# A change to a kernel

A Trainium2 kernel in raw Bass. Each change is traced through the code before it is run; then its result is given, and at the end why.

## The inputs

From the reference program:

~~~python
kernel_name = 'mk_vit_tower_d1_tok_img1024_r4_b50127'
~~~

The reference program's inputs, by name, type and shape:

~~~text
x: float32 [64, 3, 96, 96]
L0_tok_W: float32 [256, 768]
L0_tok_b: float32 [256]
L0_tok_class_token: float32 [1, 1, 256]
L0_tok_pos_embedding: float32 [1, 37, 256]
L0_attn_Wq: float32 [256, 256]
L0_attn_bq: float32 [256]
L0_attn_Wk: float32 [256, 256]
L0_attn_bk: float32 [256]
L0_attn_Wv: float32 [256, 256]
L0_attn_bv: float32 [256]
L0_attn_Wo: float32 [256, 256]
L0_attn_bo: float32 [256]
L0_attn_R: float32 [16, 16]
L0_ffn_rms_w: float32 [256]
L0_ffn_gate_w: float32 [8, 256]
L0_ffn_W1: float32 [8, 256, 1024]
L0_ffn_b1: float32 [8, 1024]
L0_ffn_W2: float32 [8, 1024, 256]
L0_ffn_b2: float32 [8, 256]
~~~

## The kernel

This version passes the check below. Parts that the changes do not touch are left out, as marked.

~~~python
from contextlib import ExitStack
import concourse.bass as bass
from concourse import mybir
F32 = mybir.dt.float32
F32R = mybir.dt.float32r
I32 = mybir.dt.int32
ALU = mybir.AluOpType
ACT = mybir.ActivationFunctionType
AX = mybir.AxisListType
P = 128
IMGS, N = 64, 37
T = IMGS * N
NT = -(-T // P)
D = 256
KD = D // P
PIX = 768
KP = PIX // P
HD = 16
GI = 8
NG = IMGS // GI
GC = GI * N
SL = 64
NE, FF = 8, 1024
KF = FF // P
NS = (T + NE * (P - 1)) // P
LN_EPS, RMS_EPS, Z_EPS = 1e-5, 1e-6, 1e-8
KB = 1024
def pipeline(eng, n, skew, body, first=None, by=2, start=0):
    lo = first or (skew + 1 + by) // by * by
    hi = n // by * by
    for i in range(start, lo):
        body(i, i % by)
    with eng.Fori(lo // by, hi // by) as j:
        for u in range(by):
            body(by * j + u, u)
    for i in range(hi, n + skew):
        body(i, i % by)
def inside(i, n):
    return not isinstance(i, int) or 0 <= i < n
def after(eng, sem, count):
    if not isinstance(count, int) or count > 0:
        eng.wait_ge(sem, count)
def settle(eng, sem, count, settled, value):
    if not isinstance(count, int):
        eng.wait_ge(settled, value)
    eng.wait_ge(sem, count)
def vit_kernel(nc, xin, w_all, Rm, tok_b, cls_tok, pos, small_d, bo, W1, b1, W2, b2, consts, ids, out):
    with ExitStack() as ctx:
        def at(name, shape, dt, offset):
            return nc.alloc_sbuf_tensor_at(name, shape, dt, offset=offset)
        def sem(name):
            return ctx.enter_context(nc.semaphore(name))
        arena_bytes = 212832
        base = -(-nc.sbuf_base // 32) * 32
        ctx.enter_context(nc.sbuf_tensor("arena", [P, arena_bytes // 4], F32))
        class Region:
            def __init__(self, start, end):
                self.at, self.end = start, end
            def put(self, name, shape, dt):
                size = 4
                for s in shape[1:]:
                    size *= s
                size = -(-size // 32) * 32
                t = at(name, shape, dt, base + self.at)
                self.at += size
                assert self.at <= self.end, (name, self.at, self.end)
                return t
        EB = 4 * (KD * FF + KF * D)
        wff = at("wff", [P, NE, KD * FF + KF * D], F32, base)
        WEMB = KP * D
        WQKV = 3 * KD * D
        top0 = NE * EB
# ... lines 73 to 82 left out
        s_sb = mid.put("s_sb", [P, KD, GC], F32)
        late1 = Region(6 * EB, top0)
        w_raw = late1.put("w_raw", [P, WEMB + WQKV + KD * D], F32)
        x_lo = [late1.put(f"x_lo{p}", [P, KP, P], F32R) for p in range(2)]
# ... lines 87 to 90 left out
        tab_tmp = late1.put("tab_tmp", [P, D], F32R)
        late2 = Region(6 * EB, top0)
        outT = late2.put("outT", [P, KD, NT * P], F32)
        kv_sb = late2.put("kv_sb", [P, 2, 2, 4 * P], F32)
        vt = [late2.put("vt0", [P, KD, GI, SL], F32), vt1]
        top = Region(top0, arena_bytes)
        cst = top.put("cst", [P, 5 * P + 2], F32)
        ident, mask = cst[:, 0:P], cst[:, P:2 * P]
        upper, ones = cst[:, 2 * P:3 * P], cst[:, 3 * P:4 * P]
        iota = cst[:, 4 * P:5 * P]
        valid = cst[:, 5 * P:5 * P + 1]
        id1 = top.put("id1", [P, NT], F32)
        small = top.put("small", [P, (3 + 1 + NE) * KD], F32)
        b_c = small[:, 0:3 * KD].rearrange("p (a k) -> p a k", k=KD)
        rms_c = small[:, 3 * KD:4 * KD]
        gate_sb = small[:, 4 * KD:].rearrange("p (k e) -> p k e", k=KD)
        b1_c = top.put("b1_c", [P, NE, KF], F32)
        eps_ln = top.put("eps_ln", [P, 1], F32)
        eps_n = top.put("eps_n", [P, 1], F32)
        eps_z = top.put("eps_z", [P, 1], F32)
        gate_rms = top.put("gate_rms", [P, KD, NE], F32)
        upper_r = top.put("upper_r", [P, P], F32R)
        unit = top.put("unit", [P, NE * NT], F32)
        mr = top.put("mr", [P, NT, 2], F32)
        std = top.put("std", [P, 2], F32)
        rstd = top.put("rstd", [P, 2], F32)
        mvt = [top.put(f"mvt{p}", [P, 2], F32) for p in range(2)]
        bn = [top.put(f"bn{p}", [P, 6], F32) for p in range(2)]
        gidx = top.put("gidx", [P, NS], I32)
        sidx = top.put("sidx", [P, NS], I32)
        slot_score = top.put("slot_score", [P, NS], F32)
        gi = [top.put(f"gi{p}", [P, 1], I32) for p in range(2)]
        si = [top.put(f"si{p}", [P, 1], I32) for p in range(2)]
        spare = top.put("spare", [P, 1], F32)
        e_tile = top.put("e_tile", [P, NS], I32)
        t19_0 = top.put("t19_0", [P, NT], F32)
        t19_1 = top.put("t19_1", [P, NT], F32)
        t19_2 = top.put("t19_2", [P, NT], F32)
        h_start = top.at
        h_tok = top.put("h_tok", [P, NT, D], F32)
        bias_start = top.at
        w1_s = [top.put(f"w1_s{p}", [P, KD, FF], F32) for p in range(2)]
        top.at += NE // 2 * FF * 4
        b2_bc = top.put("b2_bc", [P, NE, D], F32)
        work_start = top.at
        ph2 = Region(bias_start, work_start)
        wq_hi = ph2.put("wq_hi", [P, 3, KD, D], F32R)
        wq_lo = ph2.put("wq_lo", [P, 3, KD, D], F32R)
        blk = ph2.put("blk", [P, P], F32)
        r_hi = ph2.put("r_hi", [P, P], F32R)
        r_lo = ph2.put("r_lo", [P, P], F32R)
        q_hi = ph2.put("q_hi", [P, KD, GC], F32R)
        q_lo = ph2.put("q_lo", [P, KD, GC], F32R)
        k_hi = ph2.put("k_hi", [P, KD, GC], F32R)
        k_lo = ph2.put("k_lo", [P, KD, GC], F32R)
        kp = [ph2.put(f"kp{p}", [P, KD, GI, SL], F32) for p in range(2)]
        s_q = ph2.put("s_q", [P, KD, GC], F32)
        work = Region(work_start, arena_bytes)
        wo_hi = work.put("wo_hi", [P, KD, D], F32R)
        wo_lo = work.put("wo_lo", [P, KD, D], F32R)
        bo_split = work.put("bo_split", [P, D], F32R)
        ones_r = work.put("ones_r", [P, P], F32R)
        work2 = Region(work.at, arena_bytes)
        rbd_raw = ph2.put("rbd_raw", [P, P], F32)
        bo_raw = work2.put("bo_raw", [P, D], F32)
# ... lines 156 to 158 left out
        s_k = ph2.put("s_k", [P, KD, GC], F32)
        work3 = Region(work.at, arena_bytes)
        oh = [(ph2 if p < 2 else work3).put(f"oh{p}", [P, KD, P], F32R) for p in range(4)]
        ol = [(ph2 if p < 2 else work3).put(f"ol{p}", [P, KD, P], F32R) for p in range(4)]
        late3 = Region(6 * EB + 4 * KD * NT * P, top0)
        g_tok = [late3.put(f"g_tok{p}", [P, D], F32) for p in range(2)]
        gT = [late3.put(f"gT{p}", [P, KD, P], F32) for p in range(2)]
        R = NE * NT
        rw = Region(work_start, arena_bytes)
        sp_hot = rw.put("sp_hot", [P, NT, P], F32R)
        rr = Region(h_start, bias_start)
        first_max = rw.put("first_max", [P, NE, NT], F32)
        onehot = rw.put("onehot", [P, NE, NT], F32R)
# ... lines 172 to 174 left out
        mx = rw.put("mx", [P, NT], F32)
        t19 = [t19_0, t19_1, t19_2] + [rw.put(f"t19_{i}", [P, NT], F32) for i in range(3, 6)]
        slot_i = rw.put("slot_i", [P, NT], I32)
        st_i = rw.put("st_i", [P, NT], I32)
        sp_i = rw.put("sp_i", [P, NT], I32)
        t8 = [rw.put(f"t8_{i}", [P, NE], F32) for i in range(6)]
        t8i = rw.put("t8i", [P, NE], I32)
        t26 = [rw.put(f"t26_{i}", [P, NS], F32) for i in range(3)]
        cmp26 = rw.put("cmp26", [P, NS, NE], F32)
        st_hot = rr.put("st_hot", [P, NT, NS], F32)
        sc_hi = rw.put("sc_hi", [P, NT], F32R)
        payload = rr.put("payload", [P, NT, 3, NS], F32R)
        ffn_a, ffn_b = Region(h_start, bias_start), Region(work_start, arena_bytes)
        act_f = [ffn_a.put(f"act_f{p}", [P, KF, P], F32) for p in range(2)]
        h2c = [ffn_a.put(f"h2c{p}", [P, D], F32) for p in range(2)]
        y_sb = ffn_a.put("y_sb", [P, D], F32)
        row = [ffn_b.put(f"row{p}", [P, D + 2], F32) for p in range(2)]
        x_sb = [ffn_b.put(f"x_sb{p}", [P, D], F32) for p in range(2)]
        xT = [ffn_b.put(f"xT{p}", [P, KD, P], F32) for p in range(2)]
        o_sb = [ffn_b.put(f"o_sb{p}", [P, D], F32) for p in range(2)]
        bank = [ctx.enter_context(nc.psum_tensor(f"bank{i}", [P, 2, 512], F32)) for i in range(4)]
        def bk(i):
            return bank[i // 2][:, i % 2, :]
        rows_d = nc.dram_tensor("rows_scratch", [NT * P, D + 2], F32).ap()
        out_rows = out.rearrange("b n d -> (b n) d")
        s = {}
        for name in (
            "w_in0 w_in1 w_rest_in tab_in cst_in zeroed w_emb_hi w_emb_lo w_hi w_split tab_sum tab_hi tab_lo tab_done blk_done rbd_zero r_in "
            "x_in0 x_in1 x_in2 x_in3 x_hi_ready x_lo_ready emb_half emb_mm h_ready bn_done var_ready std_ready rstd_ready xhat_ready "
            "xhat_T xn_hi_ready xn_lo_ready tail_zero bo_hi bo_ready "
            "v_mm q_mm k_mm v_ready q_hi_ready q_lo_ready sq_ready k_hi_ready k_lo_ready sk_ready fq_mm fk_mm "
            "qp_ready kp_ready pair_T pair_ready kv_mm kv_ready z_ready s_mm o_mm s_copied out_ready "
            "oh_ready ol_ready wo_mm h2_bn h2_mv h2_std h2_rstd h2_kept mr_saved g_ready h2_saved gate_done gT_mm gT_ready logits_mm "
            "rt rt_act rt_pe st_hot_ready hot_ready hot_mm payload_ready payload_pool gather_table tables "
            "wff_in bias_in "
            "gi_ready si_ready row_in0 row_in1 x_ready row_copied x_T xT_ready w1_a w1_b s1_mm pre_act act_ready s2_mm y_ready o_ready "
            "o_saved0 o_saved1"
        ).split():
            s[name] = sem(name)
        S = type("S", (), s)
        x_in = [S.x_in0, S.x_in1, S.x_in2, S.x_in3]
        row_in, o_saved = [S.row_in0, S.row_in1], [S.o_saved0, S.o_saved1]
        block = ctx.enter_context(nc.Block())
        PIECES = {NT - 3: 2, NT - 2: 0, NT - 1: 1, NT: 3}
        def piece(wq, wo, c):
            return wq[:, c, :, :].rearrange("p k d -> p (k d)") if c < 3 else wo[:].rearrange("p k d -> p (k d)")
        CST = 16 * 6
        WO_BANK = (0, 1, 5, 6)
        HB = KP // 2
        @block.sync
        def _(sp):
            def load_x(i, p):
                after(sp, S.x_lo_ready, 2 * (i - 3))
                sp.dma_start(x_raw[p][:], xin[bass.ds(i, 1)].rearrange("a p k t -> (a p) k t")
                             if not isinstance(i, int) else xin[i]).then_inc(x_in[p], 16)
            wh = HB * D
            sp.dma_start(w_raw[:, 0:wh], w_all[:, 0:wh]).then_inc(S.w_in0, 16)
            load_x(0, 0)
            sp.dma_start(w_raw[:, wh:WEMB], w_all[:, wh:WEMB]).then_inc(S.w_in1, 16)
            for o in (0, 64):
                sp.dma_start(tab_raw[o:o + N, :], pos[0]).then_inc(S.tab_in, 16)
                sp.dma_start(tab_add[o:o + 1, :], cls_tok[0]).then_inc(S.tab_in, 16)
                sp.dma_start(tab_add[o + 1:o + N, :], tok_b[None, :].broadcast_to([N - 1, D])).then_inc(S.tab_in, 16)
            load_x(1, 1)
            load_x(2, 2)
            sp.dma_start(cst[:], consts).then_inc(S.cst_in, 16)
            load_x(3, 3)
            sp.dma_start(small[:], small_d).then_inc(S.cst_in, 16)
            sp.dma_start(id1[:], ids).then_inc(S.cst_in, 16)
            sp.dma_start(b1_c[:], b1).then_inc(S.cst_in, 16)
            for o in (0, 64):
                sp.dma_start(bo_raw[o:o + 1, :], bo[None, :]).then_inc(S.cst_in, 16)
            sp.dma_start(w_raw[:, WEMB:], w_all[:, WEMB:]).then_inc(S.w_rest_in, 16)
            sp.wait_ge(S.rbd_zero, 1)
            for h in range(P // HD):
                sp.dma_start(rbd_raw[h * HD:(h + 1) * HD, h * HD:(h + 1) * HD], Rm).then_inc(S.r_in, 16)
            with sp.Fori(1, NT // 4) as j:
                for p in range(4):
                    load_x(4 * j + p, p)
            for i in range(NT // 4 * 4, NT):
                load_x(i, i % 4)
            def load_expert(e, done):
                sp.dma_start(wff[:, e, 0:KD * FF].rearrange("p (k f) -> p k f", k=KD),
                             W1[e].rearrange("(k p) f -> p k f", p=P)).then_inc(done, 16)
                sp.dma_start(wff[:, e, KD * FF:].rearrange("p (k d) -> p k d", k=KF),
                             W2[e].rearrange("(k p) d -> p k d", p=P)).then_inc(done, 16)
            sp.wait_ge(S.xn_lo_ready, NT)
            load_expert(0, S.wff_in)
            load_expert(1, S.wff_in)
            load_expert(5, S.wff_in)
            sp.wait_ge(S.out_ready, NG)
            for e in range(2, 5):
                load_expert(e, S.wff_in)
            for c in range(5):
                i, n = 4 * c, min(4, NT - 4 * c)
                sp.wait_ge(S.h2_kept, i + n)
                sp.dma_start(rows_d[i * P:(i + n) * P, 0:D].rearrange("(i p) d -> p i d", p=P),
                             h_tok[:, i:i + n, :]).then_inc(S.h2_saved, 16)
            sp.wait_ge(S.g_ready, NT)
            sp.dma_start(rows_d[:, D:].rearrange("(i p) d -> p i d", p=P), mr[:]).then_inc(S.mr_saved, 16)
            sp.dma_start(b2_bc[:], b2[None].broadcast_to([P, NE, D])).then_inc(S.bias_in, 16)
            sp.wait_ge(S.logits_mm, NT)
            for e in range(6, NE):
                load_expert(e, S.wff_in)
        @block.gpsimd
        def _(pool):
            nc.gpsimd.memset(rbd_raw[:], 0.0).then_inc(S.rbd_zero, 1)
            for p in range(2):
                nc.gpsimd.memset(kp[p][:, :, :, N:], 0.0).then_inc(S.zeroed, 1)
            nc.gpsimd.memset(vt[1][:, :, :, N:], 0.0).then_inc(S.zeroed, 1)
            nc.gpsimd.memset(eps_ln[:], LN_EPS).then_inc(S.zeroed, 1)
            nc.gpsimd.memset(eps_n[:], RMS_EPS * LN_EPS)
            nc.gpsimd.memset(spare[:], 0.0)
            nc.gpsimd.memset(unit[:], 1.0)
            nc.gpsimd.memset(eps_z[:], Z_EPS).then_inc(S.zeroed, 1)
            def body(i, p):
                for h in range(2):
                    settle(pool, S.x_hi_ready, 2 * i + h + 1, S.cst_in, CST)
                    after(pool, S.emb_mm if h else S.emb_half, i - 1)
                    ks = slice(h * HB, h * HB + HB)
                    nc.gpsimd.tensor_tensor(x_lo[p % 2][:, ks, :], x_raw[p][:, ks, :], x_hi[p % 2][:, ks, :].bitcast(F32),
                                            ALU.subtract).then_inc(S.x_lo_ready, 1)
            pipeline(pool, NT, 0, body, by=4)
            pool.wait_ge(S.xn_lo_ready, NT)
            nc.gpsimd.memset(vt[0][:, :, :, N:], 0.0).then_inc(S.tail_zero, 1)
            nc.gpsimd.memset(outT[:, :, T:], 0.0).then_inc(S.tail_zero, 1)
            def low_out(i, p):
                settle(pool, S.oh_ready, i + 1, S.cst_in, CST)
                after(pool, S.wo_mm, i - 3)
                nc.gpsimd.tensor_tensor(ol[p][:], outT[:, :, bass.ds(i * P, P)], oh[p][:].bitcast(F32),
                                        ALU.subtract).then_inc(S.ol_ready, 1)
            pipeline(pool, NT, 0, low_out, by=4)
            pool.wait_ge(S.st_hot_ready, 1)
            for c, val in ((0, id1[:]), (2, t19_2[:])):
                nc.gpsimd.tensor_tensor(payload[:, :, c, :], st_hot[:], val[:, :, None].broadcast_to([P, NT, NS]),
                                        ALU.mult).then_inc(S.payload_pool, 1)
            pool.wait_ge(S.h2_saved, 16 * 5)
            pool.wait_ge(S.mr_saved, 16)
            def gather(t, p):
                pool.wait_ge(S.gather_table, 1)
                after(pool, S.x_ready, t - 1)
                after(pool, S.row_copied, t - 1)
                after(pool, row_in[p], 16 * (t // 2))
                nc.gpsimd.tensor_copy(gi[p][:], gidx[:, bass.ds(t, 1)]).then_inc(S.gi_ready, 1)
                pool.wait_ge(S.gi_ready, t + 1)
                nc.gpsimd.tensor_tensor(spare[:], spare[:], spare[:], ALU.add)
                nc.gpsimd.indirect_dma_start(
                    row[p][:], None, rows_d, bass.IndirectOffsetOnAxis(ap=gi[p][:, 0:1], axis=0)
                ).then_inc(row_in[p], 16)
            def scatter(t, p):
                if isinstance(t, int):
                    pool.wait_ge(S.tables, 1)
                settle(pool, S.o_ready, t + 1, S.tables, 1)
                after(pool, o_saved[p], 16 * (t // 2))
                nc.gpsimd.tensor_copy(si[p][:], sidx[:, bass.ds(t, 1)]).then_inc(S.si_ready, 1)
                pool.wait_ge(S.si_ready, t + 1)
                nc.gpsimd.tensor_tensor(spare[:], spare[:], spare[:], ALU.add)
                nc.gpsimd.indirect_dma_start(
                    out_rows, bass.IndirectOffsetOnAxis(ap=si[p][:, 0:1], axis=0), o_sb[p][:], None,
                    bounds_check=T - 1, oob_is_err=False).then_inc(o_saved[p], 16)
            def body4(t, p):
                if inside(t, NS):
                    gather(t, p)
                if inside(t - 3, NS):
                    scatter(t - 3, 1 - p)
            pipeline(pool, NS, 3, body4)
            pool.wait_ge(S.o_saved0, 16 * (NS // 2))
            pool.wait_ge(S.o_saved1, 16 * (NS // 2))
        @block.scalar
        def _(act):
            def w_half(h):
                act.wait_ge(S.w_in1 if h else S.w_in0, 16)
                nc.scalar.copy(wemb_hi[:, h * HB:(h + 1) * HB, :].rearrange("p k d -> p (k d)"),
                               w_raw[:, h * HB * D:(h + 1) * HB * D]).then_inc(S.w_emb_hi, 1)
            w_half(0)
            def body(i, p):
                if inside(i, NT):
                    act.wait_ge(x_in[p], 16 * (i // 4 + 1))
                    for h in range(2):
                        after(act, S.emb_mm if h else S.emb_half, i - 1)
                        ks = slice(HB, KP + 1) if h else slice(0, HB)
                        nc.scalar.copy(x_hi[p % 2][:, ks, :], x_raw[p][:, ks, :]).then_inc(S.x_hi_ready, 1)
                    if isinstance(i, int) and i == 0:
                        w_half(1)
# ... lines 359 to 366 left out
                if inside(j, NT):
                    act.wait_ge(S.xhat_T, j + 1)
                    nc.scalar.copy(xn_hi[:, :, bass.ds(j * P, P)],
                                   bk(3 - p % 2)[:, 0:D].rearrange("p (k t) -> p k t", k=KD)).then_inc(S.xn_hi_ready, 1)
                if isinstance(i, int) and i in PIECES:
                    act.wait_ge(S.w_rest_in, 16)
                    c = PIECES[i]
                    nc.scalar.copy(piece(wq_hi, wo_hi, c), w_raw[:, WEMB + c * KD * D:WEMB + (c + 1) * KD * D]).then_inc(S.w_hi, 1)
                    if c == 3:
                        act.wait_ge(S.r_in, 16 * (P // HD))
                        nc.scalar.mul(r_hi[:], rbd_raw[:], 0.25).then_inc(S.w_hi, 1)
            pipeline(act, NT, 3, body, 4, 4)
            def proj(g, mm, pair, hi, hi_ready, sq, sq_ready, bias_row, free):
                act.wait_ge(mm, g + 1)
                after(act, free, g)
                for m in range(KD):
                    ins = nc.scalar.activation(hi[:, m, :], bank[pair][:, m, 0:GC], ACT.Identity,
                                               bias=b_c[:, bias_row, m:m + 1])
                ins.then_inc(hi_ready, 1)
                for m in range(KD):
                    ins = nc.scalar.activation(sq[:, m, :], bank[pair][:, m, 0:GC], ACT.Square,
                                               bias=b_c[:, bias_row, m:m + 1])
                ins.then_inc(sq_ready, 1)
            def pairs(g, js):
                for j in js:
                    act.wait_ge(S.pair_T, 4 * g + j + 1)
                    after(act, S.kv_mm, 4 * g + j - 1)
                    nc.scalar.copy(kv_t[j % 2][:], bk(6 + j % 2)).then_inc(S.pair_ready, 1)
            def residual(i, p):
                q = p % 2
                if inside(i, NT):
                    after(act, S.wo_mm, i - 3)
                    nc.scalar.copy(oh[p][:], outT[:, :, bass.ds(i * P, P)]).then_inc(S.oh_ready, 1)
                j = i - 2
                if inside(j, NT):
# ... lines 402 to 408 left out
                if inside(j, NT):
                    act.wait_ge(S.gT_mm, j + 1)
                    nc.scalar.copy(gT[1 - q][:].rearrange("p k t -> p (k t)"), bk(3 - q)[:, 0:D]).then_inc(S.gT_ready, 1)
            def attend(i, p):
                g, h = i, i - 1
# ... lines 414 to 417 left out
                if inside(h, NG):
                    act.wait_ge(S.s_mm, h + 1)
                    after(act, S.out_ready, h)
                    nc.scalar.activation(s_sb[:], bank[2][:, :, 0:GC], ACT.Identity, bias=eps_z[:, 0:1],
                                         scale=-2.0 * HD).then_inc(S.s_copied, 1)
                if inside(g, NG):
# ... lines 424 to 430 left out
                if inside(g, NG):
                    act.wait_ge(S.fq_mm, g + 1)
                    after(act, S.o_mm, g - 1)
                    nc.scalar.activation(qp[p][:], bank[0][:, :, 0:GC], ACT.Exp).then_inc(S.qp_ready, 1)
                    act.wait_ge(S.fk_mm, g + 1)
                    after(act, S.kv_mm, 4 * (g - 1))
                    nc.scalar.activation(kp[p][:, :, :, 0:N], bank[1][:, :, 0:GC].rearrange("p m (b t) -> p m b t", b=GI),
                                         ACT.Exp).then_inc(S.kp_ready, 1)
            pipeline(act, NG, 1, attend, 2)
            act.wait_ge(S.kv_mm, 4 * NG)
            act.wait_ge(S.tail_zero, 2)
            residual(2, 2)
            act.wait_ge(S.out_ready, NG)
            pipeline(act, NT, 3, residual, 4, 4, start=3)
            act.wait_ge(S.rt, 3)
            nc.scalar.activation(rt2[:], rt1[:], ACT.Exp).then_inc(S.rt_act, 1)
            def body4(i, p):
                q = 1 - p
                t = i - 1
                if inside(t, NS):
                    e = act.value_load(e_tile[0:1, bass.ds(t, 1)], min_val=0, max_val=NE - 1)
                    after(act, S.s1_mm, t - 1)
                    nc.scalar.copy(w1_s[q][:, 0, :], wff[:, bass.ds(e, 1), 0:FF].rearrange("p a n -> p (a n)")).then_inc(S.w1_a, 1)
                def silu(t):
                    if inside(t, NS):
                        act.wait_ge(S.pre_act, t + 1)
                        nc.scalar.activation(act_f[p][:], act_f[p][:], ACT.Silu).then_inc(S.act_ready, 1)
                def rows(t):
                    if inside(t, NS):
                        act.wait_ge(S.x_T, t + 1)
                        after(act, S.s1_mm, t - 1)
                        for k in range(KD):
                            ins = nc.scalar.mul(xT[q][:, k, :], bk(6)[:, k * P:(k + 1) * P], rms_c[:, k:k + 1])
                        ins.then_inc(S.xT_ready, 1)
                rows(i - 1)
                silu(i - 2)
            act.wait_ge(S.tables, 1)
            act.wait_ge(S.wff_in, 16 * 2 * NE)
            pipeline(act, NS, 3, body4)
        @block.vector
        def _(dve):
            V = nc.vector
            V.memset(tab[:].bitcast(F32), 0.0).then_inc(S.tab_done, 1)
            for h in range(2):
                dve.wait_ge(S.w_emb_hi, h + 1)
                V.tensor_tensor(wemb_lo[:, h * HB:(h + 1) * HB, :].rearrange("p k d -> p (k d)"),
                                w_raw[:, h * HB * D:(h + 1) * HB * D],
                                wemb_hi[:, h * HB:(h + 1) * HB, :].rearrange("p k d -> p (k d)").bitcast(F32),
                                ALU.subtract).then_inc(S.w_emb_lo, 1)
            dve.wait_ge(S.tab_in, 96)
            for o in (0, 64):
# ... lines 482 to 488 left out
            V.tensor_tensor(tab[64:64 + N, :], tab_raw[64:64 + N, :], tab_tmp[64:64 + N, :].bitcast(F32),
                            ALU.subtract).then_inc(S.tab_done, 1)
            def body(i, p):
                j = i - 1
# ... lines 493 to 500 left out
                if inside(j, NT):
# ... lines 502 to 506 left out
                    V.tensor_scalar(xhat[p][:], h_tok[:, bass.ds(j, 1), :].rearrange("p a d -> p (a d)"),
                                    mvt[p][:, 0:1], rstd[:, p:p + 1],
                                    ALU.subtract, ALU.mult).then_inc(S.xhat_ready, 1)
                j = i - 3
                if inside(j, NT):
                    dve.wait_ge(S.xn_hi_ready, j + 1)
                    V.tensor_tensor(xn_lo[:, :, bass.ds(j * P, P)],
                                    bk(3 - p)[:, 0:D].rearrange("p (k t) -> p k t", k=KD),
                                    xn_hi[:, :, bass.ds(j * P, P)].bitcast(F32), ALU.subtract).then_inc(S.xn_lo_ready, 1)
                if isinstance(i, int) and i in PIECES:
                    c = PIECES[i]
                    dve.wait_ge(S.w_hi, i - (NT - 3) + 1)
                    V.tensor_tensor(piece(wq_lo, wo_lo, c), w_raw[:, WEMB + c * KD * D:WEMB + (c + 1) * KD * D],
                                    piece(wq_hi, wo_hi, c).bitcast(F32), ALU.subtract).then_inc(S.w_split, 1)
                    if c == 3:
                        dve.wait_ge(S.w_hi, 5)
                        V.scalar_tensor_tensor(r_lo[:], rbd_raw[:], 0.25, r_hi[:].bitcast(F32), ALU.mult,
                                               ALU.subtract).then_inc(S.w_split, 1)
            pipeline(dve, NT, 3, lambda i, p: body(i, p % 2), 4, 4)
            V.tensor_scalar(blk[:], mask, -0.5 / HD, None, ALU.mult).then_inc(S.blk_done, 1)
# ... lines 527 to 534 left out
            V.tensor_tensor(bo_split[64:65, :], bo_raw[64:65, :], bo_tmp[64:65, :].bitcast(F32),
                            ALU.subtract).then_inc(S.bo_ready, 1)
            def low_part(g, pair, bias_row, hi, hi_ready, other, lo, lo_ready, free):
                dve.wait_ge(hi_ready, g + 1)
                dve.wait_ge(other, g + 1)
                after(dve, free, g)
                for m in range(KD):
                    ins = V.scalar_tensor_tensor(lo[:, m, :], bank[pair][:, m, 0:GC], b_c[:, bias_row, m:m + 1],
                                                 hi[:, m, :].bitcast(F32), ALU.add, ALU.subtract)
                ins.then_inc(lo_ready, 1)
            def mask_kv(g, p, half_i):
                dve.wait_ge(S.kv_mm, 4 * g + 2 * half_i + 2)
                after(dve, S.o_mm, g)
                for u in range(2):
                    ins = V.tensor_tensor(kv_sb[:, half_i, u, :].rearrange("p (a c) -> p a c", a=4),
                                          bk(4 + u).rearrange("p (a c) -> p a c", a=4),
                                          mask[:, None, :].broadcast_to([P, 4, P]), ALU.mult)
                ins.then_inc(S.kv_ready, 1)
# ... lines 553 to 579 left out
            def stats(i, p):
# ... lines 581 to 588 left out
                if inside(j, NT):
# ... lines 590 to 595 left out
                    V.tensor_scalar(g_tok[q][:], h_tok[:, bass.ds(j, 1), :].rearrange("p a d -> p (a d)"),
                                    mvt[q][:, 0:1], mvt[q][:, 1:2],
                                    ALU.subtract, ALU.mult).then_inc(S.g_ready, 1)
            pipeline(dve, NT, 2, stats, 4, 4)
            def it(x):
                return x[:, None, :].broadcast_to([P, NE, NT])
            def ex(x):
                return x[:, :, None].broadcast_to([P, NE, NT])
# ... lines 604 to 606 left out
            def r(name, ins):
                done[name] = len(done) + 1
                ins.then_inc(S.rt, 1)
            def need(name):
                dve.wait_ge(S.rt, done[name])
# ... lines 612 to 639 left out
            r("before", V.tensor_tensor(tot[:], rt1[:], tot[:], ALU.subtract))
# ... lines 641 to 689 left out
            need("e")
            r("e_tile", V.tensor_scalar(e_tile[:], t26[0][:], float(NE - 1), None, ALU.min))
            dve.wait_ge(S.hot_mm, NT)
            V.tensor_scalar(gidx[:], bk(7)[:, 0:NS], -1.0, 0.0, ALU.add, ALU.max).then_inc(S.gather_table, 1)
            r("empty", V.tensor_scalar(t26[1][:], bk(7)[:, 0:NS], 0.0, 4096.0, ALU.is_equal, ALU.mult))
            r("score_part", V.tensor_copy(t26[2][:], bk(7)[:, NS:2 * NS]))
            need("empty")
            r("sidx", V.scalar_tensor_tensor(sidx[:], bk(7)[:, 0:NS], -1.0, t26[1][:], ALU.add, ALU.add))
            need("score_part")
            V.tensor_tensor(slot_score[:], bk(7)[:, 2 * NS:3 * NS], t26[2][:], ALU.add).then_inc(S.tables, 1)
            def body4(i, p):
                q = 1 - p
                t = i - 1
                if inside(t, NS):
                    e = dve.value_load(e_tile[0:1, bass.ds(t, 1)], min_val=0, max_val=NE - 1)
                    after(dve, S.s1_mm, t - 1)
                    V.tensor_copy(w1_s[q][:, 1, :], wff[:, bass.ds(e, 1), FF:2 * FF].rearrange("p a n -> p (a n)")).then_inc(S.w1_b, 1)
                t = i - 2
                if inside(t, NS):
                    e = dve.value_load(e_tile[0:1, bass.ds(t, 1)], min_val=0, max_val=NE - 1)
                    dve.wait_ge(S.s1_mm, t + 1)
                    after(dve, S.s2_mm, t - 1)
                    V.tensor_tensor(act_f[p][:], bank[p][:].rearrange("p a (b t) -> p (a b) t", t=P),
                                    b1_c[:, bass.ds(e, 1), :].rearrange("p a k -> p (a k)")[:, :, None].broadcast_to([P, KF, P]),
                                    ALU.add).then_inc(S.pre_act, 1)
                t = i - 3
                if inside(t, NS):
                    e = dve.value_load(e_tile[0:1, bass.ds(t, 1)], min_val=0, max_val=NE - 1)
                    dve.wait_ge(S.s2_mm, t + 1)
                    V.tensor_tensor(y_sb[:], bk(7)[:, 0:D], b2_bc[:, bass.ds(e, 1), :].rearrange("p a d -> p (a d)"),
                                    ALU.add).then_inc(S.y_ready, 1)
                    dve.wait_ge(S.y_ready, t + 1)
                    after(dve, o_saved[q], 16 * (t // 2))
                    V.scalar_tensor_tensor(o_sb[q][:], y_sb[:], slot_score[:, bass.ds(t, 1)], h2c[q][:],
                                           ALU.mult, ALU.add).then_inc(S.o_ready, 1)
                t = i - 1
                if inside(t, NS):
                    dve.wait_ge(row_in[q], 16 * (t // 2 + 1))
                    after(dve, S.o_ready, t - 1)
                    V.tensor_copy(h2c[q][:], row[q][:, 0:D]).then_inc(S.row_copied, 1)
                if inside(i, NS):
                    dve.wait_ge(row_in[p], 16 * (i // 2 + 1))
                    after(dve, S.x_T, i - 1)
                    V.tensor_scalar(x_sb[p][:], row[p][:, 0:D], row[p][:, D:D + 1], row[p][:, D + 1:D + 2],
                                    ALU.subtract, ALU.mult).then_inc(S.x_ready, 1)
            dve.wait_ge(S.tables, 1)
            dve.wait_ge(S.wff_in, 16 * 2 * NE)
            dve.wait_ge(S.bias_in, 16)
            pipeline(dve, NS, 3, body4)
        @block.tensor
        def _(pe):
            def mm(o, lhsT, rhs, first, last):
                return nc.tensor.matmul(o, lhsT, rhs, start=first, stop=last, skip_group_check=True)
            def mm3(o, w, x, first, last):
                mm(o, w[1], x[0], first, False)
                mm(o, w[0], x[1], False, False)
                return mm(o, w[0], x[0], False, last)
            def project(g, which, pair):
                for m in range(KD):
                    for k in range(KD):
                        ins = mm3(bank[pair][:, m, 0:GC],
                                  (wq_hi[:, which, k, m * P:(m + 1) * P], wq_lo[:, which, k, m * P:(m + 1) * P]),
                                  (xn_hi[:, k, bass.ds(g * GC, GC)], xn_lo[:, k, bass.ds(g * GC, GC)]),
                                  k == 0, k == KD - 1)
                return ins
            def stage1(i, p):
                if inside(i, NT):
                    after(pe, S.h_ready, i - 1)
                    after(pe, S.bn_done, i - 1)
                    for k in range(KP):
                        if k % HB == 0:
                            pe.wait_ge(S.x_lo_ready, 2 * i + k // HB + 1)
                            if isinstance(i, int) and i == 0:
                                pe.wait_ge(S.w_emb_lo, k // HB + 1)
                        ins = mm3(bk(p)[:, 0:D], (x_hi[p][:, k, :], x_lo[p][:, k, :]),
                                  (wemb_hi[:, k, :], wemb_lo[:, k, :]), k == 0, False)
                        if k == HB - 1:
                            ins.then_inc(S.emb_half, 1)
                    if isinstance(i, int) and i == 0:
                        pe.wait_ge(S.tab_done, 2)
                    mm(bk(p)[:, 0:D], x_hi[p][:, KP, :], tab[:], False, True).then_inc(S.emb_mm, 1)
                if isinstance(i, int) and i == NT:
                    pe.wait_ge(S.w_split, 1)
# ... lines 773 to 788 left out
            def feature(pair, hi, lo, sq, between=None):
                for m in range(KD):
                    o = bank[pair][:, m, 0:GC]
                    for n, (w, x) in enumerate(((r_lo, hi), (r_hi, lo), (r_hi, hi), (blk, sq))):
                        ins = mm(o, w[:], x[:, m, :], n == 0, n == 3)
                        if between:
                            between(4 * m + n)
                return ins
            def output(h, ph, n):
                b, m = n // KD, n % KD
                if n == 0:
                    pe.wait_ge(S.kv_ready, 2 * h + 1)
                    pe.wait_ge(S.pair_ready, 4 * h + 4)
                if n == GI:
                    pe.wait_ge(S.kv_ready, 2 * h + 2)
                c = (b // 2 % 2) * 2 * P + m * P
                return mm(bk(6 + m)[:, b * N:(b + 1) * N], kv_sb[:, b // 4, b % 2, c:c + P],
                          qp[ph][:, m, b * N:(b + 1) * N], True, True)
            def pair_T(g, p, j):
                pe.wait_ge(S.kp_ready, g + 1)
                pe.wait_ge(S.v_ready, g + 1)
                after(pe, S.pair_ready, 4 * g + j - 1)
                if j < 2:
                    after(pe, S.out_ready, g)
                o = bk(6 + j % 2)
                for c, buf in enumerate((vt[p], kp[p])):
                    for m in range(KD):
                        ins = nc.tensor.transpose(o[:, (2 * c + m) * P:(2 * c + m + 1) * P], buf[:, m, 2 * j:2 * j + 2, :].rearrange("p b t -> p (b t)"),
                                                  ident)
                ins.then_inc(S.pair_T, 1)
            def pair_kv(g, j):
                pe.wait_ge(S.pair_ready, 4 * g + j + 1)
                if j == 2:
                    pe.wait_ge(S.kv_ready, 2 * g + 1)
                for u in range(2):
                    for m in range(KD):
                        ins = mm(bk(4 + u)[:, ((j % 2) * 2 + m) * P:((j % 2) * 2 + m + 1) * P],
                                 kv_t[j % 2][64 * u:64 * u + N, (2 + m) * P:(3 + m) * P],
                                 kv_t[j % 2][64 * u:64 * u + N, m * P:(m + 1) * P], True, True)
                ins.then_inc(S.kv_mm, 1)
# ... lines 829 to 911 left out
            pe.wait_ge(S.rt, 7)
            mm(bk(5)[:, 0:R], upper_r[:], onehot[:].rearrange("p e i -> p (e i)"), True, True)
            mm(bk(6)[:, 0:R], ones_r[:], onehot[:].rearrange("p e i -> p (e i)"), True, True).then_inc(S.rt_pe, 1)
            pe.wait_ge(S.payload_ready, 1)
            pe.wait_ge(S.payload_pool, 2)
            for i in range(NT):
                if i in (0, NT // 2):
                    pe.wait_ge(S.hot_ready, 1 if i == 0 else 2)
                mm(bk(7)[:, 0:3 * NS], sp_hot[:, i, :], payload[:, i, :, :].rearrange("p c s -> p (c s)"),
                   i == 0, i == NT - 1).then_inc(S.hot_mm, 1)
            def x_T(t, p):
                pe.wait_ge(S.x_ready, t + 1)
                after(pe, S.xT_ready, t)
                for k in range(KD):
                    ins = nc.tensor.transpose(bk(6)[:, k * P:(k + 1) * P], x_sb[p][:, k * P:(k + 1) * P], ident)
                ins.then_inc(S.x_T, 1)
            def weights(e, start, n):
                return wff[:, bass.ds(e, 1), start:start + n].rearrange("p a n -> p (a n)")
            def body4(i, p):
                q = 1 - p
                if isinstance(i, int) and i == 2:
                    x_T(1, 1)
                t = i - 2
                if inside(t, NS):
                    pe.wait_ge(S.xT_ready, t + 1)
                    pe.wait_ge(S.w1_a, t + 1)
                    pe.wait_ge(S.w1_b, t + 1)
                    after(pe, S.pre_act, t - 1)
                    for f in range(KF):
                        for k in range(KD):
                            ins = mm(bank[p][:, f // 4, f % 4 * P:(f % 4 + 1) * P], w1_s[p][:, k, f * P:(f + 1) * P],
                                     xT[p][:, k, :], k == 0, k == KD - 1)
                    ins.then_inc(S.s1_mm, 1)
                if inside(i - 1, NS) and not (isinstance(i, int) and i == 2):
                    x_T(i - 1, q)
                t = i - 3
                if inside(t, NS):
                    e = pe.value_load(e_tile[0:1, bass.ds(t, 1)], min_val=0, max_val=NE - 1)
                    after(pe, S.o_ready, t)
                    pe.wait_ge(S.act_ready, t + 1)
                    for k in range(KF):
                        ins = mm(bk(7)[:, 0:D], act_f[q][:, k, :], weights(e, KD * FF + k * D, D), k == 0, k == KF - 1)
                    ins.then_inc(S.s2_mm, 1)
            pe.wait_ge(S.tables, 1)
            pipeline(pe, NS, 3, body4)
def kernel(**inputs):
    import numpy as np
    import concourse.bacc as bacc
    from concourse.bass_utils import run_bass_kernel_spmd
    f = np.float32
    def blocks(w):
        k, m = w.shape
        return np.ascontiguousarray(w.reshape(k // P, P, m).transpose(1, 0, 2).reshape(P, -1))
    x = np.asarray(inputs["x"])
    patches = np.zeros((PIX, IMGS, N), x.dtype)
# ... lines 967 to 976 left out
    w_all = np.concatenate([blocks(np.asarray(inputs[n]).T) for n in
                            ("L0_tok_W", "L0_attn_Wq", "L0_attn_Wk", "L0_attn_Wv", "L0_attn_Wo")], axis=1)
    head = np.arange(P) // HD
    consts = np.concatenate([
        np.eye(P, dtype=f), (head[:, None] == head[None, :]).astype(f),
        (np.arange(P)[:, None] < np.arange(P)[None, :]).astype(f), np.ones((P, P), f),
        np.tile(np.arange(P, dtype=f), (P, 1)),
        np.tile((np.arange(P) < T - (NT - 1) * P).astype(f)[:, None], (1, 2))], axis=1)
# ... lines 985 to 998 left out
    args = [nc.dram_tensor(k, v.shape, mybir.dt.from_np(v.dtype), kind="ExternalInput").ap() for k, v in arrays.items()]
    out = nc.dram_tensor("out", (IMGS, N, D), F32, kind="ExternalOutput").ap()
# ... lines 1001 to 1004 left out
~~~

## The check

Each version is built for the chip and then run in the instruction-level simulator with its race detector on. The run must end, and the outputs must be finite and agree with the reference within bounds. A version can fail by a data race, a semaphore race, a deadlock, NaN or inf, wrong values, a read of memory that it has not written, or a refusal by the build. The simulator fills memory that was never written with NaN and refuses most reads of bytes that still belong to an earlier tile.

## Change 1, to the kernel above

~~~diff
--- before.py
+++ after.py
@@ -109,6 +109,7 @@
         eps_n = top.put("eps_n", [P, 1], F32)
         eps_z = top.put("eps_z", [P, 1], F32)
         gate_rms = top.put("gate_rms", [P, KD, NE], F32)
+        count_start = top.at
         upper_r = top.put("upper_r", [P, P], F32R)
         unit = top.put("unit", [P, NE * NT], F32)
         mr = top.put("mr", [P, NT, 2], F32)
@@ -129,8 +130,8 @@
         h_start = top.at
         h_tok = top.put("h_tok", [P, NT, D], F32)
         bias_start = top.at
-        w1_s = [top.put(f"w1_s{p}", [P, KD, FF], F32) for p in range(2)]
-        top.at += NE // 2 * FF * 4
+        w2_hi = [top.put(f"w2_hi{p}", [P, KF, D], F32R) for p in range(2)]
+        w2_lo = [top.put(f"w2_lo{p}", [P, KF, D], F32R) for p in range(2)]
         b2_bc = top.put("b2_bc", [P, NE, D], F32)
         work_start = top.at
         ph2 = Region(bias_start, work_start)
@@ -185,13 +186,15 @@
         sc_hi = rw.put("sc_hi", [P, NT], F32R)
         payload = rr.put("payload", [P, NT, 3, NS], F32R)
         ffn_a, ffn_b = Region(h_start, bias_start), Region(work_start, arena_bytes)
-        act_f = [ffn_a.put(f"act_f{p}", [P, KF, P], F32) for p in range(2)]
+        w1_s = ffn_a.put("w1_s", [P, KD, FF], F32)
+        act_hi = [ffn_a.put("act_hi0", [P, KF, P], F32R), ffn_a.put("act_hi1", [P, KF, P], F32R)]
+        xT = [ffn_a.put("xT0", [P, KD, P], F32), ffn_b.put("xT1", [P, KD, P], F32)]
+        row = [ffn_b.put(f"row{p}", [P, D + 2], F32) for p in range(2)]
+        x_sb = Region(count_start, h_start).put("x_sb", [P, D], F32)
+        act_lo = [ffn_b.put(f"act_lo{p}", [P, KF, P], F32R) for p in range(2)]
         h2c = [ffn_a.put(f"h2c{p}", [P, D], F32) for p in range(2)]
-        y_sb = ffn_a.put("y_sb", [P, D], F32)
-        row = [ffn_b.put(f"row{p}", [P, D + 2], F32) for p in range(2)]
-        x_sb = [ffn_b.put(f"x_sb{p}", [P, D], F32) for p in range(2)]
-        xT = [ffn_b.put(f"xT{p}", [P, KD, P], F32) for p in range(2)]
-        o_sb = [ffn_b.put(f"o_sb{p}", [P, D], F32) for p in range(2)]
+        o_sb = Region(top0 + 4 * P, top0 + 4 * 4 * P).put("o_sb", [P, D], F32)
+        act_f = ffn_b.put("act_f", [P, KF, P], F32)
         bank = [ctx.enter_context(nc.psum_tensor(f"bank{i}", [P, 2, 512], F32)) for i in range(4)]
         def bk(i):
             return bank[i // 2][:, i % 2, :]
@@ -207,13 +210,13 @@
             "oh_ready ol_ready wo_mm h2_bn h2_mv h2_std h2_rstd h2_kept mr_saved g_ready h2_saved gate_done gT_mm gT_ready logits_mm "
             "rt rt_act rt_pe st_hot_ready hot_ready hot_mm payload_ready payload_pool gather_table tables "
             "wff_in bias_in "
-            "gi_ready si_ready row_in0 row_in1 x_ready row_copied x_T xT_ready w1_a w1_b s1_mm pre_act act_ready s2_mm y_ready o_ready "
-            "o_saved0 o_saved1"
+            "gi_ready si_ready row_in0 row_in1 x_ready row_copied x_T xT_ready w1_a w1_b w2_hi_ready w2_lo_ready s1_mm pre_act act_ready act_hi_ready act_lo_ready s2_mm y_ready o_ready "
+            "o_saved"
         ).split():
             s[name] = sem(name)
         S = type("S", (), s)
         x_in = [S.x_in0, S.x_in1, S.x_in2, S.x_in3]
-        row_in, o_saved = [S.row_in0, S.row_in1], [S.o_saved0, S.o_saved1]
+        row_in = [S.row_in0, S.row_in1]
         block = ctx.enter_context(nc.Block())
         PIECES = {NT - 3: 2, NT - 2: 0, NT - 1: 1, NT: 3}
         def piece(wq, wo, c):
@@ -325,21 +328,25 @@
                 if isinstance(t, int):
                     pool.wait_ge(S.tables, 1)
                 settle(pool, S.o_ready, t + 1, S.tables, 1)
-                after(pool, o_saved[p], 16 * (t // 2))
+                after(pool, S.o_saved, 16 * t)
                 nc.gpsimd.tensor_copy(si[p][:], sidx[:, bass.ds(t, 1)]).then_inc(S.si_ready, 1)
                 pool.wait_ge(S.si_ready, t + 1)
                 nc.gpsimd.tensor_tensor(spare[:], spare[:], spare[:], ALU.add)
                 nc.gpsimd.indirect_dma_start(
-                    out_rows, bass.IndirectOffsetOnAxis(ap=si[p][:, 0:1], axis=0), o_sb[p][:], None,
-                    bounds_check=T - 1, oob_is_err=False).then_inc(o_saved[p], 16)
+                    out_rows, bass.IndirectOffsetOnAxis(ap=si[p][:, 0:1], axis=0), o_sb[:], None,
+                    bounds_check=T - 1, oob_is_err=False).then_inc(S.o_saved, 16)
             def body4(t, p):
                 if inside(t, NS):
                     gather(t, p)
+                if inside(t - 2, NS):
+                    settle(pool, S.act_hi_ready, t - 2 + 1, S.gather_table, 1)
+                    after(pool, S.s2_mm, t - 2 - 1)
+                    nc.gpsimd.tensor_tensor(act_lo[p][:], act_f[:], act_hi[p][:].bitcast(F32),
+                                            ALU.subtract).then_inc(S.act_lo_ready, 1)
                 if inside(t - 3, NS):
                     scatter(t - 3, 1 - p)
             pipeline(pool, NS, 3, body4)
-            pool.wait_ge(S.o_saved0, 16 * (NS // 2))
-            pool.wait_ge(S.o_saved1, 16 * (NS // 2))
+            pool.wait_ge(S.o_saved, 16 * NS)
         @block.scalar
         def _(act):
             def w_half(h):
@@ -446,15 +453,24 @@
             nc.scalar.activation(rt2[:], rt1[:], ACT.Exp).then_inc(S.rt_act, 1)
             def body4(i, p):
                 q = 1 - p
+                t = i - 2
+                if inside(t, NS):
+                    e = act.value_load(e_tile[0:1, bass.ds(t, 1)], min_val=0, max_val=NE - 1)
+                    after(act, S.s2_mm, t - 1)
+                    nc.scalar.copy(w2_hi[p][:].rearrange("p k d -> p (k d)"),
+                                   wff[:, bass.ds(e, 1), KD * FF:].rearrange("p a n -> p (a n)")).then_inc(S.w2_hi_ready, 1)
                 t = i - 1
                 if inside(t, NS):
                     e = act.value_load(e_tile[0:1, bass.ds(t, 1)], min_val=0, max_val=NE - 1)
-                    after(act, S.s1_mm, t - 1)
-                    nc.scalar.copy(w1_s[q][:, 0, :], wff[:, bass.ds(e, 1), 0:FF].rearrange("p a n -> p (a n)")).then_inc(S.w1_a, 1)
+                    after(act, S.s1_mm, t)
+                    nc.scalar.copy(w1_s[:, 0, :], wff[:, bass.ds(e, 1), 0:FF].rearrange("p a n -> p (a n)")).then_inc(S.w1_a, 1)
                 def silu(t):
                     if inside(t, NS):
                         act.wait_ge(S.pre_act, t + 1)
-                        nc.scalar.activation(act_f[p][:], act_f[p][:], ACT.Silu).then_inc(S.act_ready, 1)
+                        nc.scalar.activation(act_f[:], act_f[:], ACT.Silu).then_inc(S.act_ready, 1)
+                        act.wait_ge(S.act_ready, t + 1)
+                        after(act, S.s2_mm, t - 1)
+                        nc.scalar.copy(act_hi[p][:], act_f[:]).then_inc(S.act_hi_ready, 1)
                 def rows(t):
                     if inside(t, NS):
                         act.wait_ge(S.x_T, t + 1)
@@ -699,28 +715,35 @@
             V.tensor_tensor(slot_score[:], bk(7)[:, 2 * NS:3 * NS], t26[2][:], ALU.add).then_inc(S.tables, 1)
             def body4(i, p):
                 q = 1 - p
+                t = i - 2
+                if inside(t, NS):
+                    e = dve.value_load(e_tile[0:1, bass.ds(t, 1)], min_val=0, max_val=NE - 1)
+                    dve.wait_ge(S.w2_hi_ready, t + 1)
+                    V.tensor_tensor(w2_lo[p][:].rearrange("p k d -> p (k d)"),
+                                    wff[:, bass.ds(e, 1), KD * FF:].rearrange("p a n -> p (a n)"),
+                                    w2_hi[p][:].rearrange("p k d -> p (k d)").bitcast(F32), ALU.subtract).then_inc(S.w2_lo_ready, 1)
                 t = i - 1
                 if inside(t, NS):
                     e = dve.value_load(e_tile[0:1, bass.ds(t, 1)], min_val=0, max_val=NE - 1)
-                    after(dve, S.s1_mm, t - 1)
-                    V.tensor_copy(w1_s[q][:, 1, :], wff[:, bass.ds(e, 1), FF:2 * FF].rearrange("p a n -> p (a n)")).then_inc(S.w1_b, 1)
+                    after(dve, S.s1_mm, t)
+                    V.tensor_copy(w1_s[:, 1, :], wff[:, bass.ds(e, 1), FF:2 * FF].rearrange("p a n -> p (a n)")).then_inc(S.w1_b, 1)
                 t = i - 2
                 if inside(t, NS):
                     e = dve.value_load(e_tile[0:1, bass.ds(t, 1)], min_val=0, max_val=NE - 1)
                     dve.wait_ge(S.s1_mm, t + 1)
-                    after(dve, S.s2_mm, t - 1)
-                    V.tensor_tensor(act_f[p][:], bank[p][:].rearrange("p a (b t) -> p (a b) t", t=P),
+                    after(dve, S.act_lo_ready, t)
+                    V.tensor_tensor(act_f[:], bank[p][:].rearrange("p a (b t) -> p (a b) t", t=P),
                                     b1_c[:, bass.ds(e, 1), :].rearrange("p a k -> p (a k)")[:, :, None].broadcast_to([P, KF, P]),
                                     ALU.add).then_inc(S.pre_act, 1)
                 t = i - 3
                 if inside(t, NS):
                     e = dve.value_load(e_tile[0:1, bass.ds(t, 1)], min_val=0, max_val=NE - 1)
                     dve.wait_ge(S.s2_mm, t + 1)
-                    V.tensor_tensor(y_sb[:], bk(7)[:, 0:D], b2_bc[:, bass.ds(e, 1), :].rearrange("p a d -> p (a d)"),
+                    V.tensor_tensor(bk(7)[:, 0:D], bk(7)[:, 0:D], b2_bc[:, bass.ds(e, 1), :].rearrange("p a d -> p (a d)"),
                                     ALU.add).then_inc(S.y_ready, 1)
                     dve.wait_ge(S.y_ready, t + 1)
-                    after(dve, o_saved[q], 16 * (t // 2))
-                    V.scalar_tensor_tensor(o_sb[q][:], y_sb[:], slot_score[:, bass.ds(t, 1)], h2c[q][:],
+                    after(dve, S.o_saved, 16 * t)
+                    V.scalar_tensor_tensor(o_sb[:], bk(7)[:, 0:D], slot_score[:, bass.ds(t, 1)], h2c[q][:],
                                            ALU.mult, ALU.add).then_inc(S.o_ready, 1)
                 t = i - 1
                 if inside(t, NS):
@@ -729,8 +752,8 @@
                     V.tensor_copy(h2c[q][:], row[q][:, 0:D]).then_inc(S.row_copied, 1)
                 if inside(i, NS):
                     dve.wait_ge(row_in[p], 16 * (i // 2 + 1))
-                    after(dve, S.x_T, i - 1)
-                    V.tensor_scalar(x_sb[p][:], row[p][:, 0:D], row[p][:, D:D + 1], row[p][:, D + 1:D + 2],
+                    after(dve, S.x_T, i)
+                    V.tensor_scalar(x_sb[:], row[p][:, 0:D], row[p][:, D:D + 1], row[p][:, D + 1:D + 2],
                                     ALU.subtract, ALU.mult).then_inc(S.x_ready, 1)
             dve.wait_ge(S.tables, 1)
             dve.wait_ge(S.wff_in, 16 * 2 * NE)
@@ -923,10 +946,8 @@
                 pe.wait_ge(S.x_ready, t + 1)
                 after(pe, S.xT_ready, t)
                 for k in range(KD):
-                    ins = nc.tensor.transpose(bk(6)[:, k * P:(k + 1) * P], x_sb[p][:, k * P:(k + 1) * P], ident)
+                    ins = nc.tensor.transpose(bk(6)[:, k * P:(k + 1) * P], x_sb[:, k * P:(k + 1) * P], ident)
                 ins.then_inc(S.x_T, 1)
-            def weights(e, start, n):
-                return wff[:, bass.ds(e, 1), start:start + n].rearrange("p a n -> p (a n)")
             def body4(i, p):
                 q = 1 - p
                 if isinstance(i, int) and i == 2:
@@ -939,18 +960,19 @@
                     after(pe, S.pre_act, t - 1)
                     for f in range(KF):
                         for k in range(KD):
-                            ins = mm(bank[p][:, f // 4, f % 4 * P:(f % 4 + 1) * P], w1_s[p][:, k, f * P:(f + 1) * P],
+                            ins = mm(bank[p][:, f // 4, f % 4 * P:(f % 4 + 1) * P], w1_s[:, k, f * P:(f + 1) * P],
                                      xT[p][:, k, :], k == 0, k == KD - 1)
                     ins.then_inc(S.s1_mm, 1)
                 if inside(i - 1, NS) and not (isinstance(i, int) and i == 2):
                     x_T(i - 1, q)
                 t = i - 3
                 if inside(t, NS):
-                    e = pe.value_load(e_tile[0:1, bass.ds(t, 1)], min_val=0, max_val=NE - 1)
                     after(pe, S.o_ready, t)
-                    pe.wait_ge(S.act_ready, t + 1)
+                    pe.wait_ge(S.w2_lo_ready, t + 1)
+                    pe.wait_ge(S.act_lo_ready, t + 1)
                     for k in range(KF):
-                        ins = mm(bk(7)[:, 0:D], act_f[q][:, k, :], weights(e, KD * FF + k * D, D), k == 0, k == KF - 1)
+                        ins = mm3(bk(7)[:, 0:D], (act_hi[q][:, k, :], act_lo[q][:, k, :]),
+                                  (w2_hi[q][:, k, :], w2_lo[q][:, k, :]), k == 0, k == KF - 1)
                     ins.then_inc(S.s2_mm, 1)
             pe.wait_ge(S.tables, 1)
             pipeline(pe, NS, 3, body4)
~~~

### Trace

1. The diff in order.
 - `count_start` marks the bytes before `upper_r`.
 - `w2_hi`/`w2_lo` pairs replace the `w1_s` pair and the 16384-byte skip.
 - FFN buffers: `w1_s`, `act_f`, `x_sb`, `o_sb` become single; `act_hi`, `act_lo` are new pairs; `xT` is split over `ffn_a`/`ffn_b`; `y_sb` goes.
 - Semaphores: four ready counters are added; `o_saved` replaces a pair.
 - Pool: `act_lo` subtract, scatter from one `o_sb`.
 - Scalar: `w2_hi` copy, `act_hi` copy.
 - Vector: `w2_lo`, in-place `bk(7)`, stricter waits.
 - Tensor: stage 2 becomes `mm3` over float32r pairs; its `value_load` goes.

2. Space. EB = 16384, so top0 = 131072. `cst` 2592, `id1` 96, `small` 96, `b1_c` 256, three eps 96 and `gate_rms` 64 give count_start = 134272. Then 512 + 608 + 160 + 64 + 64 + 64 + 384 + 128 + 32 + 128 + 288 gives h_start = 136704. `h_tok` is 19456, so bias_start = 156160. Four w2 buffers take 32768, equal to the old 16384 + 16384. With `b2_bc`, work_start = 197120, leaving 15712 bytes. `ffn_a`: 8192 + 8192 + 1024 + 2048 = 19456, exactly the limit, and the assertion is `<=`. `ffn_b`: 1024 + 2112 + 8192 + 4096 = 15424. Both fit.

3. Does `x_sb` destroy live data? It takes 1024 bytes: `upper_r` and 512 bytes of `unit`. `mr` begins at +1120 and is untouched. `upper_r` is read by the PE matmul before `hot_mm`; Vector does `dve.wait_ge(S.hot_mm, NT)` and PE matmuls complete in order. Printed FFN code uses neither. Any reader of `unit` is in left-out lines, before the FFN. `o_sb` covers bytes 512 to 1536 of `cst`: `mask` and `upper`. `ident` is bytes 0 to 511, so the transposes keep their operand.

4. Does the earlier write of `w1_s` over `h_tok` bytes meet the `rows_d` save DMA? Scalar writes w1_s[:,0,:], bytes 0 to 4095 of that region, at i=1 after `S.tables` and `wff_in`, with no row wait. The same bytes hold `st_hot` (1984 bytes) and `payload` (to 7912), written before `tables`. Pool writes `payload` before its own `h2_saved` wait, so ordering against the save must be in the left-out lines before `st_hot`; those are not visible. Readers of `payload` finish by `hot_mm` 19, which precedes `tables`. Vector writes its half at i=1, after `row_in[0]` at i=0, which follows Pool's `h2_saved` 80. `act_hi`, `xT0` and `h2c` follow a gathered row in the same way. No printed line is violated.

5. Gather begins on `gather_table`, earlier than `tables`. `row` now sits at 1024 to 3135 of the work region, inside `sp_hot` (9728 bytes). `sp_hot` is dead after `hot_mm` 19. `t26`, still used by Vector, lies beyond 9728. `act_f` at 11328 overlays routing temporaries, but Vector writes it after its own `tables` wait. `act_lo` is written after `act_hi_ready`, later still.

6. First trips. NS = 26, loops are 0..5, 6..25, 26..28.
 - i=0: Vector writes x_sb(0).
 - i=1: PE does x_T(0); Scalar and Vector fill w1_s(0); Scalar writes xT(0); Vector waits `x_T` 1 and writes x_sb(1).
 - i=2: PE does x_T(1), then s1(0). Scalar does w2_hi(0), then waits `s1_mm` 1 for w1_s(1). Vector waits `w2_hi_ready` 1, does w2_lo(0), waits `s1_mm` 1, then act_f(0). Scalar's rows(1) has `x_T` 2; silu(0) has `pre_act` 1; then `act_hi`. Pool has act_lo(0).
 - i=3: PE s1(1) has `w1_a`, `w1_b`, `xT_ready` 2; s2(0) has `w2_lo_ready` 1 and `act_lo_ready` 1.
 
 Every wait is met by an earlier item.

7. Could a middle trip, i=10, cycle? Scalar w2_hi(8) needs `s2_mm` 7, s2(6) on PE trip 9. That needs act_lo(6) from Pool trip 8, w2_lo(6) from Vector trip 8, and `o_ready` 6 from Vector trip 8. Scalar w1_s(9) needs `s1_mm` 9, PE trip 10's first group, fed by trip 9 copies. Vector act_f(8) needs `act_lo_ready` 8, Pool trip 9. Pool trip 9 first does gather(9), needing `row_copied` 8 from Vector trip 8. Vector o(7) needs s2(7), on PE trip 10 after x_T(9), whose `x_ready` 10 came from Vector trip 9. It also needs `o_saved` 112, scatter(6) on Pool trip 9. Vector x_sb(10) needs `x_T` 10, on PE trip 10. All edges point backwards; no cycle.

8. Reuse of each buffer.
 - `act_f`: Vector overwrites after `act_lo_ready` t; Pool read it after `act_hi_ready`, so silu and the Scalar copy are done. `act.wait_ge(S.act_ready, t + 1)` orders the in-place result before its copy.
 - `act_hi[p]`: `s2_mm` t-1 covers PE reader t-2, and PE had waited for Pool's act_lo(t-2).
 - `act_lo[p]`: same count.
 - `w2_hi[p]`: same, and PE had waited for `w2_lo_ready`, so Vector's read ended.
 - `w2_lo[p]`: Vector has no `s2_mm` wait of its own there, but `dve.wait_ge(S.w2_hi_ready, t + 1)` inherits Scalar's.
 - `w1_s`: both writers wait `s1_mm` t.
 - `x_sb`: `x_T` i covers x_T(i-1).
 - `o_sb`: `o_saved` 16*t covers scatter(t-1).
 
 Parity: Pool, Scalar and Vector use p with t=i-2; PE uses q with t=i-3. These match.

9. Is the single `o_saved` ambiguous? The Trainium skill's page on DMA warns that two in-flight DMAs on one semaphore can satisfy a count early. Here scatter(t) waits 16*t first, so only one is in flight. The last count is 416, equal to `16 * NS`.

10. Operands. `bk(7)` in place: F32, one PSUM input plus SBUF `b2_bc`; the Trainium skill's PSUM page allows Vector 4-byte writes and one PSUM tensor input. `y_ready` t+1 separates the two operations, and PE refills only after `o_ready` t. Pool's subtract touches SBUF only. The float32r operands are each produced under F32R tiles, N=256, one start and one stop per group, bank 7 alone. The three products retain the low parts of weights and activations.

11. Tail. At i=27 Pool does act_lo(25) and scatter(24); at 28 scatter(25), while PE does s2(25) at 28. Counters end at 26. Vector holds one extra `value_load` per body; no printed line shows a register limit being reached.

12. No fault is found. The riskiest new access is Vector's `w2_lo[p]` overwrite while PE may still read it, closed by `dve.wait_ge(S.w2_hi_ready, t + 1)` behind Scalar's `after(act, S.s2_mm, t - 1)`. Residual doubt rests on unseen routing lines around `h_tok` and `unit`. The forecast is a pass.

Verdict before the run: it passes the check (chance of passing: 88 in 100).

### Result

The version passed the check.

## Why change 1 passed

A near version failed with a data race:

~~~text
RaceCondition: Single-core race (core 0)
WRITE(act_f_185) without proper synchronization with prior op WRITE(xT1_176) which is Activation instruction #286, but this WRITE is only synchronized with Activation instructions through #284.
Prior Instruction I-1294 : ACT Activation wait:S[x_T]>=2 out=[dt.float32@xT1_176_set:[[256, 128], [1, 128]]] in=[dt.float32@bank3_set:[[1024, 128], [1, 128]], 0, dt.float32@small_76_set+6:[[24, 128], [1, 1]], 0] func=ActivationFunctionType.Identity 
[cut]
~~~

From that version to this one:

~~~diff
--- before.py
+++ after.py
@@ -110,4 +110,5 @@
         eps_z = top.put("eps_z", [P, 1], F32)
         gate_rms = top.put("gate_rms", [P, KD, NE], F32)
+        count_start = top.at
         upper_r = top.put("upper_r", [P, P], F32R)
         unit = top.put("unit", [P, NE * NT], F32)
@@ -185,14 +186,14 @@
         sc_hi = rw.put("sc_hi", [P, NT], F32R)
         payload = rr.put("payload", [P, NT, 3, NS], F32R)
-        ffn_a, ffn_b, ffn_c = Region(h_start, bias_start), Region(work_start, arena_bytes), Region(work_start, arena_bytes)
+        ffn_a, ffn_b = Region(h_start, bias_start), Region(work_start, arena_bytes)
         w1_s = ffn_a.put("w1_s", [P, KD, FF], F32)
         act_hi = [ffn_a.put("act_hi0", [P, KF, P], F32R), ffn_a.put("act_hi1", [P, KF, P], F32R)]
         xT = [ffn_a.put("xT0", [P, KD, P], F32), ffn_b.put("xT1", [P, KD, P], F32)]
         row = [ffn_b.put(f"row{p}", [P, D + 2], F32) for p in range(2)]
-        x_sb = ffn_b.put("x_sb", [P, D], F32)
+        x_sb = Region(count_start, h_start).put("x_sb", [P, D], F32)
         act_lo = [ffn_b.put(f"act_lo{p}", [P, KF, P], F32R) for p in range(2)]
-        h2c = [ffn_b.put(f"h2c{p}", [P, D], F32) for p in range(2)]
-        o_sb = ffn_b.put("o_sb", [P, D], F32)
-        act_f = ffn_c.put("act_f", [P, KF, P], F32)
+        h2c = [ffn_a.put(f"h2c{p}", [P, D], F32) for p in range(2)]
+        o_sb = Region(top0 + 4 * P, top0 + 4 * 4 * P).put("o_sb", [P, D], F32)
+        act_f = ffn_b.put("act_f", [P, KF, P], F32)
         bank = [ctx.enter_context(nc.psum_tensor(f"bank{i}", [P, 2, 512], F32)) for i in range(4)]
         def bk(i):
~~~

The easiest thing to break was address overlap, because nearly all the free bytes are used.

In the near version `ffn_c` restarted at `work_start`. There `act_f` (4096 bytes) lay over `xT1` (1024), both `row` buffers (2112) and 960 bytes of `x_sb`. The message names `WRITE(act_f_185)` against Activation #286, the `xT1` write that waits for `x_T` 2, which is `rows(1)`. The colliding write is likely act_f(0): Vector's waits there, `s1_mm` 1 among them, do not cover that Scalar write. Once the two share bytes, act_f(0) could also destroy the xT(1) that s1(1) reads (not run to values).

In the passing version `act_f = ffn_b.put("act_f", [P, KF, P], F32)` follows `xT1`, `row` and `act_lo` in one allocator. It starts at 1024 + 2112 + 8192 = 11328 and ends at 15424, under 15712. Keeping all the old `ffn_b` buffers would have needed 19520 bytes. Room came from moving out `x_sb`, `h2c` and `o_sb`, 4096 bytes together: `h2c` fills `ffn_a` to exactly 19456, `x_sb` takes `upper_r` and part of `unit`, and `o_sb` takes `mask` and `upper`.

The deciding rule comes from the message: writes to the same bytes by different engines need a wait that covers the earlier one. The disjoint addresses come from the code.

The trace in hindsight. The forecast was right. Steps 2 and 5 decided it: the region sums, and `act_f` at 11328, past `xT1` and `row`. They never say outright that `act_f` must avoid `xT1`, and step 12 names `w2_lo[p]` as riskiest instead, while the near version failed on placement.

The recounted sums (134272, 136704, 19456, 15712, 15424, 416) agree.

Step 4 rested on left-out lines for the order between the `rows_d` save and the overwrite of `h_tok`, and its byte ranges assume that the hidden lines put nothing before `st_hot`. Step 3 left readers of `unit` to hidden lines. The pass settles both doubts for the simulator only; a chip was not run.

To carry over. When buffers are repacked into overlaid regions, write out the byte range of each buffer live in the same loop. Check that two regions starting at the same offset hold no buffers that different engines use in the same trips without a wait.
